# A change to a kernel

A Trainium2 kernel in Tile for eight cores. Each change is traced through the code before it is run; then its result is given, and at the end why.

## The inputs

From the reference program:

~~~python
kernel_name = 'mk_seq_postln_d1_jaxref_r8_97627a'
~~~

The reference program's inputs, by name, type and shape, before any split over the cores:

~~~text
L0_attn_x: bfloat16 [4, 512, 256]
L0_attn_Wq: bfloat16 [256, 512]
L0_attn_Wk: bfloat16 [256, 128]
L0_attn_Wv: bfloat16 [256, 128]
L0_attn_Wo: bfloat16 [512, 256]
L0_attn_lambda_q1: bfloat16 [16]
L0_attn_lambda_k1: bfloat16 [16]
L0_attn_lambda_q2: bfloat16 [16]
L0_attn_lambda_k2: bfloat16 [16]
L0_attn_gn_w: bfloat16 [512]
L0_attn_gn_b: bfloat16 [512]
L0_ffn_router_w: bfloat16 [8, 256]
L0_ffn_w_gate_up: bfloat16 [8, 256, 1024]
L0_ffn_w_down: bfloat16 [8, 512, 256]
L0_ffn_shared_gate_up: bfloat16 [256, 1024]
L0_ffn_shared_down: bfloat16 [512, 256]
~~~

## The kernel

This version passes the check below. Parts that the changes do not touch are left out, as marked.

~~~python
import ml_dtypes
import numpy as np
import concourse.bass as bass
import concourse.tile as tile
from concourse import mybir
from concourse.libnrt import PhysicalAddress, logical_to_physical_core_id
from concourse.replica_groups import get_dma_mask_from_physical
AF = mybir.ActivationFunctionType
OP = mybir.AluOpType
F32 = mybir.dt.float32
F16 = mybir.dt.float16
BF = mybir.dt.bfloat16
AX = mybir.AxisListType
ALL = [list(range(8))]
EPS = 1e-5
SAFE = 1600.0
CAP = 64
YW = 144
def input_shard_spec():
    return {
        "L0_attn_x": (("core_a", "core_b"), None, None),
        "L0_attn_Wq": (None, "hbm"),
        "L0_attn_Wk": (None, "hbm"),
        "L0_attn_Wv": (None, "hbm"),
        "L0_attn_Wo": ("hbm", None),
        "L0_attn_gn_w": ("hbm",),
        "L0_attn_gn_b": ("hbm",),
    }
def _route(arm, r):
    base = arm.logical - arm.logical % 8
    peer = PhysicalAddress.from_phys(logical_to_physical_core_id(base + r, arm.node_id_4), node_id=arm.node_id_4)
    mask = get_dma_mask_from_physical(arm.pa.phys, peer.phys)
    return dict(pid=peer.pnc, routing_id=peer.rid, dma_engine_mask=mask)
def _consts():
# ... lines 35 to 40 left out
    for tm in range(4):
# ... lines 42 to 46 left out
    iota = np.tile(np.arange(512)[None, :], (128, 1))
    e64 = np.tile(64.0 * np.tile(np.arange(8.0), 2)[None, :], (128, 1))
    pp = np.arange(128)[:, None]
    mj = np.arange(8)[None, :]
    hq = (pp // 32 == mj % 4) * (pp % 32 // 16 == mj // 4)
# ... lines 52 to 54 left out
    blk = (p[:, None] // 32 == p[None, :] // 32) / 32.0
    f = np.concatenate(
        [blk, blk / 512.0, np.tile(np.arange(8.0)[None, :], (128, 1)), np.ones((128, 128)), np.tile([[0.0, EPS]], (128, 1))], 1
# ... lines 58 to 61 left out
def kernel(tc, ins, outs):
    nc = tc.nc
    V, S, G, T = nc.vector, nc.scalar, nc.gpsimd, nc.tensor
    I = {k.replace("L0_", ""): v for k, v in ins.items()}
# ... lines 66 to 70 left out
    HW = h_np.shape[1]
    FW = f_np.shape[1]
    POOL = [mybir.EngineType.Pool]
    ENG = [mybir.EngineType.PE, mybir.EngineType.Activation, mybir.EngineType.DVE, mybir.EngineType.Pool]
# ... lines 75 to 79 left out
    ):
        def S2(shape, dt, name):
            return PS.tile(shape, dt, name=name, tag="s", bufs=2)
        def O1(shape, dt, name):
            return PS.tile(shape, dt, name=name, tag="o", bufs=3)
        xs = W.tile([128, 4, 256], BF, name="xs")
        eye_b = W.tile([128, 128], BF, name="eye_b")
        ch = W.tile([128, HW], F16, name="ch")
        cf = W.tile([128, FW], F32, name="cf")
        hx = W.tile([128, 2, 272], BF, name="hx")
        wcat = W.tile([128, 2, 272], F16, name="wcat")
        wq = W.tile([128, 2, 256], BF, name="wq")
        wqx = W.tile([128, 2, 2, 2, 4, 2, 16], BF, name="wqx")
        wk = W.tile([128, 2, 64], BF, name="wk")
        wkx = W.tile([128, 2, 4, 2, 16], BF, name="wkx")
        wv = W.tile([128, 2, 64], BF, name="wv")
        wo = W.tile([128, 2, 256], BF, name="wo")
        gw = W.tile([128, 2], BF, name="gw")
        gb = W.tile([128, 2], BF, name="gb")
        lamt = W.tile([128, 4, 16], BF, name="lamt")
        rw8 = W.tile([8, 256], BF, name="rw8")
        sgu = W.tile([128, 2, 1024], BF, name="sgu")
        sdn = W.tile([128, 4, 256], BF, name="sdn")
        wgu = [W.tile([128, 2, 1024], BF, name=f"wgu{e}") for e in range(8)]
        wdn = [W.tile([128, 4, 256], BF, name=f"wdn{e}") for e in range(8)]
        every = W.tile([128, 8, 512], BF, name="every")
        done = W.tile([128, 8, 2], BF, name="done")
        junk = W.tile([128, 512], BF, name="junk")
        junk1 = W.tile([128, 2], F32, name="junk1")
        with tc.manual_schedule(engines={mybir.EngineType.PE, mybir.EngineType.Activation, mybir.EngineType.DVE, mybir.EngineType.Pool}):
# ... lines 110 to 120 left out
            ones_b = W.tile([128, 128], BF, name="ones_b")
            V.memset(ones_b[:], 1.0)
            mhalf = W.tile([128, 2], F32, name="mhalf")
# ... lines 124 to 139 left out
            for e in range(8):
                nc.sync.dma_start(out=wgu[e][:], in_=I["ffn_w_gate_up"][e].rearrange("(k p) c -> p k c", p=128))
                nc.sync.dma_start(out=wdn[e][:], in_=I["ffn_w_down"][e].rearrange("(k p) c -> p k c", p=128))
            tq = ch[:, 0:512]
            sel = [ch[:, 512 + 128 * i : 640 + 128 * i] for i in range(4)]
            hmask = ch[:, 1024:1036]
            ones = ch[:, 1036:1164]
            eye_h = ch[:, 1164:1292]
            ustr = ch[:, 1292:1420]
            iota = ch[:, 1420:1932]
            e64 = ch[:, 1932:1948]
            blk = cf[:, 0:128]
            blks = cf[:, 128:256]
            io8 = cf[:, 256:264]
            ones_f = cf[:, 264:392]
            epsrow = cf[:, 392:394]
            wps = PS.tile([128, 512], F32, name="wps", tag="warm", bufs=1)
            def warm(n, cols=512):
                for _ in range(n):
                    T.matmul(wps[:, 0:cols], lhsT=junk[:, 0:128], rhs=junk[:, 0:cols], start=True, stop=True)
            warm(6)
            xT = W.tile([128, 2, 512], BF, name="xT")
# ... lines 162 to 186 left out
            km = W.tile([128, 512], F16, name="km")
            qall = W.tile([128, 4, 512], F16, name="qall")
            qa = [qall[:, 2 * t : 2 * t + 2, :] for t in range(2)]
            kall = W.tile([128, 4, 512], F16, name="kall")
            kr = [kall[:, 2 * t : 2 * t + 2, :] for t in range(2)]
            def qmm(t, m):
                qp = O1([128, 512], F32, "qp")
                for k in range(2):
                    T.matmul(qp[:], lhsT=wqx[:, k, t, m].rearrange("p j h d -> p (j h d)"), rhs=xT[:, k, :], start=k == 0, stop=k == 1)
                return qp
            def kproj(t, m, sg=None):
                krp = O1([128, 512], F32, "krp")
                T.matmul(krp[:], lhsT=sel[t * 2 + m], rhs=km[:], start=True, stop=True)
                if sg is None:
                    S.copy(kr[t][:, m, :], krp[:])
                else:
                    V.tensor_scalar(kr[t][:, m, :], krp[:], sg, None, op0=OP.mult)
            amax = W.tile([128, 3], F32, name="amax")
            sgm = W.tile([128, 2], F32, name="sgm")
            bx = W.tile([128, 2], F32, name="bx")
            kn = W.tile([128, 4], F32, name="kn")
            bm = W.tile([128, 20], BF, name="bm")
            def qraw(t, tile):
                for k in range(2):
                    T.matmul(tile, lhsT=wq[:, k, t * 128 : t * 128 + 128], rhs=xT[:, k, :], start=k == 0, stop=k == 1)
            def absmax(i, tile):
                V.tensor_reduce(amax[:, i : i + 1], tile, axis=AX.X, op=OP.max, apply_absolute_value=True)
            def masked(i):
                lo, n = ((0, 4), (4, 8), (12, 8))[i]
                am = amax[:, i : i + 1]
                V.scalar_tensor_tensor(bm[:, lo : lo + n], hmask[:, 8:12] if i == 0 else hmask[:, 0:8], am, am.to_broadcast([128, n]), op0=OP.mult, op1=OP.mult)
            def bound(lo, hi):
                bp = O1([128, 12], F32, "bp")
                T.matmul(bp[:, 0 : hi - lo], lhsT=ones_b[:], rhs=bm[:, lo:hi], start=True, stop=True)
                return bp
            def sigma(bp, t):
                if t == 0:
                    V.tensor_copy(kn[:], bp[:, 0:4])
                pr = K.tile([128, 2, 4], F32, name="pr")
                q0 = 4 if t == 0 else 0
                V.tensor_tensor_reduce(
                    pr[:], bp[:, q0 : q0 + 8].rearrange("p (m j) -> p m j", m=2), kn[:, 2 * t : 2 * t + 2].unsqueeze(2).to_broadcast([128, 2, 4]),
                    1.0, 0.0, OP.mult, OP.max, bx[:, t : t + 1],
                )
                V.tensor_scalar(sgm[:, t : t + 1], bx[:, t : t + 1], SAFE, None, op0=OP.is_le)
# ... lines 232 to 245 left out
            lp = W.tile([128, 2, 16], F32, name="lp")
            ls = W.tile([128, 2], F32, name="ls")
            le = W.tile([128, 2], F32, name="le")
            nlam = W.tile([128, 1], F32, name="nlam")
            lv = lamt[:].rearrange("p (a b) c -> p a b c", b=2)
            va = W.tile([128, 4, 4, 33], F16, name="va")
            va5 = va[:].rearrange("p k (t m) d -> p k t m d", m=2)
            def vproj():
                V.memset(va[:, :, :, 32:33], 1.0)
                vp = O1([128, 4, 2, 32], F32, "vp")
# ... lines 256 to 264 left out
                V.tensor_copy(va5[:, :, :, 0, 0:32], vp[:])
            def lam_v():
                V.scalar_tensor_tensor(nlam[:], le[:, 1:2], -0.2, le[:, 0:1], op0=OP.add, op1=OP.subtract)
                V.tensor_scalar(va5[:, :, :, 1, 0:32], va5[:, :, :, 0, 0:32], nlam[:], None, op0=OP.mult)
            def lam_dve():
                V.tensor_tensor(lp[:], lv[:, :, 0, :], lv[:, :, 1, :], op=OP.mult)
                V.reduce_sum(ls[:], lp[:], axis=AX.X)
            def lam_exp():
                S.activation(le[:], ls[:], AF.Exp)
            pt = {}
            late = []
            def clamp():
                p, pf, v, pat = late.pop(0)
                V.tensor_scalar(p[:], pf[:], 60000.0, None, op0=OP.min)
                G.affine_select(out=v, in_=v, pattern=pat, compare_op=OP.is_ge, fill=0.0, base=0, channel_multiplier=-1)
            def scores(t, jp, kind, m):
                first = t == 0 and m == 0 and jp == 0 and kind != "C"
                st = S2([128, 2, 512], F32, "st")
                p = PTP.tile([128, 2, 512], F16, name=f"pt{t}{jp}{kind}{m}")
                pt[t, jp, kind, m] = p
                if kind == "A":
                    parts = [(m, 0, 0, 512, 0)]
                elif kind == "B":
                    parts = [(m, 1, 128, 384, 0), (m, 3, 384, 128, 384)]
                else:
                    parts = [(0, 2, 256, 256, 0), (1, 2, 256, 256, 256)]
                for mm, kt, q0, n, c0 in parts:
                    for jj in range(2):
                        r = 32 * (2 * jp + jj)
                        T.matmul(
                            st[:, jj, c0 : c0 + n],
                            lhsT=kr[t][r : r + 32, mm, kt * 128 : kt * 128 + 128],
                            rhs=qa[t][r : r + 32, mm, q0 : q0 + n],
                            start=True,
                            stop=True,
                        )
                if kind == "A":
                    v = p[:, :, 0:128]
                    pat = [[0, 2], [1, 128]]
                elif kind == "B":
                    v = p[:].rearrange("p j (s c) -> p j s c", c=128)[:, :, 0:4:3, :]
                    pat = [[0, 2], [0, 2], [1, 128]]
                else:
                    v = p[:].rearrange("p j (s c) -> p j s c", c=256)[:, :, :, 0:128]
                    pat = [[0, 2], [0, 2], [1, 128]]
                if first:
                    pf = PTP.tile([128, 2, 512], F32, name=f"pf{kind}")
                    S.activation(pf[:], st[:], AF.Exp, scale=0.25)
                    late.append((p, pf, v, pat))
                    return
                S.activation(p[:], st[:], AF.Exp, scale=0.25)
                G.affine_select(out=v, in_=v, pattern=pat, compare_op=OP.is_ge, fill=0.0, base=0, channel_multiplier=-1)
            def pv(t, jp, m):
                o = O1([128, 2, 4, 33], F32, "o")
                A, B, C = pt[t, jp, "A", m], pt[t, jp, "B", m], pt[t, jp, "C", 0]
                for jj in range(2):
                    for q in range(4):
                        order = [kt for kt in (2, 1, 3, 0) if kt <= q] if m == 1 else list(range(q + 1))
                        for i, kt in enumerate(order):
                            if kt == 0:
                                l = A[:, jj, q * 128 : q * 128 + 128]
                            elif kt == 1:
                                l = B[:, jj, (q - 1) * 128 : q * 128]
                            elif kt == 2:
                                l = C[:, jj, m * 256 + (q - 2) * 128 : m * 256 + (q - 1) * 128]
                            else:
                                l = B[:, jj, 384:512]
                            T.matmul(o[:, jj, q, :], lhsT=l, rhs=va[:, kt, 2 * t + m, :], start=i == 0, stop=i == q)
                r = K.tile([128, 2, 4], F32, name="r")
                V.reciprocal(r[:], o[:, :, :, 32])
                d = W.tile([128, 4, 2, 32], F16, name=f"d{t}{jp}{m}")
                V.tensor_tensor(
                    d[:].rearrange("p q j d -> p j q d"), o[:, :, :, 0:32], r[:].unsqueeze(3).to_broadcast([128, 2, 4, 32]), op=OP.mult
                )
                return d
            gw8 = W.tile([128, 2], F32, name="gw8")
            gb8 = W.tile([128, 2], F32, name="gb8")
            on = W.tile([128, 2, 512], F16, name="on")
            tps = {}
            def otrans(t, jp, d0, d1):
                if (t, jp) == (1, 1):
                    tps[t, 64] = [(O1([128, 256], F32, "tpa"), 0, 256), (O1([128, 256], F32, "tpb"), 256, 512)]
                elif jp == 0:
                    tps[t, 0] = [(O1([128, 512], F32, "tp"), 0, 512)]
                lo = 64 * jp
                for tp, c0, c1 in tps.get((t, lo), tps[t, 0]):
                    for q in range(c0 // 128, c1 // 128):
                        for i, d in enumerate((d0, d1)):
                            T.matmul(
                                tp[lo : lo + 64, q * 128 - c0 : q * 128 + 128 - c0],
                                lhsT=d[:, q].rearrange("p a b -> p (a b)"),
                                rhs=eye_h,
                                start=i == 0,
                                stop=i == 1,
                            )
            gst = {}
            def gn_stats(t, lo, hi):
                parts = tps[t, lo]
                n = len(parts)
                st = K.tile([128, 2], F32, name="gst")
                gst[t, lo] = st
                bs = K.tile([128, 2, 6], F32, name="bs")
                mv = K.tile([128, 2], F32, name="mv")
                for i, (tp, c0, c1) in enumerate(parts):
                    V.bn_stats(bs[lo:hi, i, :], tp[lo:hi, :])
                V.bn_aggr(mv[lo:hi, :], bs[lo:hi, 0:n].rearrange("p a b -> p (a b)"))
                V.scalar_tensor_tensor(st[lo:hi, 1:2], mv[lo:hi, 0:1], mv[lo:hi, 0:1], mv[lo:hi, 1:2], op0=OP.mult, op1=OP.add)
                V.tensor_scalar(st[lo:hi, 0:1], mv[lo:hi, 0:1], -1.0, None, op0=OP.mult)
            def gn_apply(t, lo, hi):
                hp = O1([128, 2], F32, "hp")
                T.matmul(hp[lo:hi, :], lhsT=ones_f[0:1, lo:hi], rhs=epsrow[0:1, :], start=True, stop=False)
                T.matmul(hp[lo:hi, :], lhsT=blk[lo:hi, lo:hi], rhs=gst[t, lo][lo:hi, :], start=False, stop=True)
                hs = K.tile([128, 2], F32, name="hs")
                V.tensor_copy(hs[lo:hi, :], hp[lo:hi, :])
                pm = K.tile([128, 1], F32, name="pm")
                V.tensor_scalar(pm[lo:hi, :], hp[lo:hi, 0:1], -1.0, None, op0=OP.mult)
                nv = K.tile([128, 4], F32, name="nv")
                V.scalar_tensor_tensor(nv[lo:hi, 0:1], hs[lo:hi, 0:1], pm[lo:hi, :], hs[lo:hi, 1:2], op0=OP.mult, op1=OP.add)
                G.tensor_tensor(nv[lo:hi, 1:2], nv[lo:hi, 0:1], mhalf[lo:hi, 0:1], op=OP.pow)
                gst[t, lo, "s"] = hs, nv
            def gn_apply2(t, lo, hi, *engines):
                hs, nv = gst[t, lo, "s"]
                V.tensor_tensor(nv[lo:hi, 2:3], nv[lo:hi, 1:2], gw8[lo:hi, t : t + 1], op=OP.mult)
                V.scalar_tensor_tensor(nv[lo:hi, 3:4], hs[lo:hi, 0:1], nv[lo:hi, 2:3], gb8[lo:hi, t : t + 1], op0=OP.mult, op1=OP.add)
                sc, bi = nv[lo:hi, 2:3], nv[lo:hi, 3:4]
                for (tp, c0, c1), eng in zip(tps[t, lo], engines):
                    if eng is S:
                        S.activation(on[lo:hi, t, c0:c1], tp[lo:hi, :], AF.Identity, scale=sc, bias=bi)
                    else:
                        V.tensor_scalar(on[lo:hi, t, c0:c1], tp[lo:hi, :], sc, bi, op0=OP.mult, op1=OP.add)
            rc = W.tile([8, 256], F32, name="rc")
            rs1 = W.tile([8, 1], F32, name="rs1")
            rhl = W.tile([8, 2, 256], BF, name="rhl")
            rwT = W.tile([128, 2, 2, 8], BF, name="rwT")
            woT = W.tile([128, 2, 256], BF, name="woT")
            def router_a():
                V.reduce_sum(rs1[:], rw8[:], axis=AX.X)
                V.tensor_scalar(rs1[:], rs1[:], 1.0 / 256, None, op0=OP.mult)
                V.tensor_scalar(rc[:], rw8[:], rs1[:], None, op0=OP.subtract)
                V.tensor_copy(rhl[:, 0, :], rc[:])
                V.tensor_tensor(rhl[:, 1, :], rc[:], rhl[:, 0, :], op=OP.subtract)
            def router_b():
                rp = O1([128, 2, 2, 8], BF, "rp")
                for p in range(2):
                    for k in range(2):
                        T.transpose(rp[:, k, p, :], rhl[:, p, k * 128 : k * 128 + 128], eye_b[0:8, 0:8])
                V.tensor_copy(rwT[:], rp[:])
                V.tensor_scalar(hx[:, :, 256:272], rwT[:].rearrange("p k a b -> p k (a b)"), 0.5, None, op0=OP.mult)
                wp = O1([128, 2, 256], BF, "wp")
                for k in range(2):
                    for c in range(2):
                        T.transpose(wp[:, k, c * 128 : c * 128 + 128], wo[:, c, k * 128 : k * 128 + 128], eye_b[:])
                V.tensor_copy(woT[:], wp[:])
            def router_c():
                w2p = O1([128, 2, 8], F32, "w2p")
                for c in range(2):
                    n = 0
                    for k in range(2):
                        for p in range(2):
                            T.matmul(w2p[:, c, :], lhsT=woT[:, k, c * 128 : c * 128 + 128], rhs=rwT[:, k, p, :], start=n == 0, stop=n == 3)
                            n += 1
                w2f = W.tile([128, 2, 8], F32, name="w2f")
                V.tensor_copy(w2f[:], w2p[:])
                V.tensor_copy(wcat[:, :, 256:264], w2f[:])
                V.tensor_tensor(wcat[:, :, 264:272], w2f[:], wcat[:, :, 256:264], op=OP.subtract)
                V.tensor_copy(wcat[:, :, 0:256], wo[:])
                V.tensor_scalar(gw8[:], gw[:], 0.8, None, op0=OP.mult)
                V.tensor_scalar(gb8[:], gb[:], 0.8, None, op0=OP.mult)
# ... lines 433 to 435 left out
            N = len(units)
            dd = {}
            pvat, otat = {}, {}
            for t in range(2):
                for jp in range(2):
                    for m in range(2):
                        last = max(units.index(u) for u in ((t, jp, "A", m), (t, jp, "B", m), (t, jp, "C", 0)))
                        pvat[last + ((4, 3, 3, 2)[2 * jp + m] if t == 0 else 2)] = (t, jp, m)
                    otat[last + (5 if t + jp == 0 else 4)] = (t, jp)
            def qnext(m):
                qp = qmm(1, m)
                V.tensor_tensor(qa[1][:, m, :], qp[:], tq, op=OP.mult)
            def bnd(t):
                bps[t] = bound(*((0, 12), (12, 20))[t])
            def qraw1():
                qr = O1([128, 512], F32, "qr1")
                qraw(1, qr[:])
                absmax(2, qr[:])
                masked(2)
            flag = W.tile([1, 4], mybir.dt.int32, name="flag")
            def flag_a():
                V.tensor_reduce(bx[:, 0:1], sgm[:], axis=AX.X, op=OP.min)
                V.tensor_scalar(flag[0:1, 0:1], bx[0:1, 0:1], 0.0, None, op0=OP.is_equal)
            def k_scale():
                V.tensor_scalar(kr[0][:, 0, :], kr[0][:, 0, :], sgm[:, 0:1], None, op0=OP.mult)
            hooks = {
                0: (lambda: warm(2), lambda: bnd(0), lambda: warm(3), lambda: sigma(bps[0], 0), k_scale, lambda: kproj(0, 1, sgm[:, 0:1])),
                2: (lambda: qnext(0), lam_dve),
                3: (lambda: qnext(1), qraw1),
                4: (vproj, clamp, lam_exp),
                5: (lambda: bnd(1), lambda: sigma(bps[1], 1), clamp, lam_v),
                6: (lambda: kproj(1, 0, sgm[:, 1:2]),),
                7: (lambda: kproj(1, 1, sgm[:, 1:2]),),
                9: (flag_a, router_a),
                12: (router_b,),
                15: (router_c,),
                14: (lambda: gn_stats(0, 0, 128),),
                16: (lambda: gn_apply(0, 0, 128),),
                17: (lambda: gn_apply2(0, 0, 128, V),),
                18: (lambda: gn_stats(1, 0, 64),),
            }
            WARM = {0: (0, 0), 2: (1, 128), 3: (0, 0), 4: (1, 512), 5: (1, 512), 6: (1, 384), 7: (1, 512), 15: (0, 0)}
# ... lines 478 to 493 left out
            ysend = W.tile([128, 4, YW], F32, name="ysend")
            yr = W.tile([128, 2, 2, YW], F32, name="yr")
            chunks = [(0, 128, 0), (0, 64, 1), (64, 128, 1)]
            def x_chunk(qq=range(4)):
                for q in qq:
                    qs = slice(q * 128, q * 128 + 128)
                    for k in range(2):
                        T.matmul(yp[q // 2][:, q % 2, 0:272], lhsT=xT[:, k, qs], rhs=hx[:, k, :], start=k == 0, stop=False)
            def wo_chunk(i):
                lo, hi, t = chunks[i]
                for q in range(4):
                    qs = slice(q * 128, q * 128 + 128)
                    T.matmul(yp[q // 2][:, q % 2, 0:272], lhsT=on[lo:hi, t, qs], rhs=wcat[lo:hi, t, :], start=False, stop=i == 2)
            x_chunk((0, 1))
            gn_apply(1, 0, 64)
            d1 = pv(1, 1, 1)
            gn_apply2(1, 0, 64, S)
            x_chunk((2, 3))
            otrans(1, 1, dd[1, 1, 0], d1)
            gn_stats(1, 64, 128)
# ... lines 514 to 519 left out
            with tc.If(exact > 0):
                dfs = W.tile([128, 4, 4, 128], F16, name="dfs")
                with tc.For_i(0, 4, 1) as tm:
                    qst = K.tile([128, 512], F16, name="qst")
                    kst = K.tile([128, 512], F16, name="kst")
                    vst = K.tile([128, 4, 33], F16, name="vst")
                    V.tensor_copy(qst[:], qall[:, bass.ds(tm, 1), :].rearrange("p a c -> p (a c)"))
                    V.tensor_copy(kst[:], kall[:, bass.ds(tm, 1), :].rearrange("p a c -> p (a c)"))
                    V.tensor_copy(vst[:], va[:, :, bass.ds(tm, 1), :].rearrange("p k a c -> p k (a c)"))
                    for j in range(4):
                        r = 32 * j
                        for q in range(4):
# ... lines 532 to 534 left out
                            sf = K.tile([128, 512], F32, name="sf")
                            S.copy(sf[:, 0:n], sp[:, 0:n])
                            G.affine_select(out=sf[:, q * 128 : n], in_=sf[:, q * 128 : n], pattern=[[-1, 128]], compare_op=OP.is_ge, fill=-1e30, base=0, channel_multiplier=1)
                            nm = K.tile([128, 1], F32, name="nm")
                            V.tensor_reduce(nm[:], sf[:, 0:n], axis=AX.X, op=OP.max)
                            V.tensor_scalar(nm[:], nm[:], -0.25, None, op0=OP.mult)
                            ep = K.tile([128, 512], F16, name="ep")
# ... lines 542 to 546 left out
                            eT = K.tile([128, 512], F16, name="eT")
# ... lines 548 to 551 left out
                            ri = K.tile([128, 1], F32, name="ri")
# ... lines 553 to 562 left out
                x_chunk()
                wo_chunk(0)
                wo_chunk(1)
# ... lines 566 to 579 left out
            warm(8)
            zp = [O1([128, 256], F32, f"zp{tt}") for tt in range(2)]
            cu = O1([128, 2, 8], F32, "cu")
            T.matmul(cu[:].rearrange("p a b -> p (a b)"), lhsT=ones[0:1, :], rhs=e64[0:1, :], start=True, stop=False)
# ... lines 584 to 586 left out
            lg = W.tile([128, 2, 8], F32, name="lg")
            mx = W.tile([128, 2, 8], F32, name="mx")
            ix = W.tile([128, 2, 8], mybir.dt.uint32, name="ix")
            oh = W.tile([128, 2, 8], F16, name="oh")
            lsum = W.tile([128, 2, 16], F32, name="lsum")
            V.tensor_tensor(lsum[:], yr[:, 0, :, 128:YW], yr[:, 1, :, 128:YW], op=OP.add)
            V.tensor_tensor(lg[:], lsum[:, :, 0:8], lsum[:, :, 8:16], op=OP.add)
            for tt in range(2):
                V.max(mx[:, tt, :], lg[:, tt, :])
            for tt in range(2):
                V.max_index(ix[:, tt, :], mx[:, tt, :], lg[:, tt, :])
            V.tensor_tensor(oh[:], io8.unsqueeze(1).to_broadcast([128, 2, 8]), ix[:, :, 0:1].to_broadcast([128, 2, 8]), op=OP.is_equal)
            T.matmul(cu[:, 0, :], lhsT=ustr, rhs=oh[:, 0, :], start=False, stop=False)
            T.matmul(cu[:, 1, :], lhsT=ustr, rhs=oh[:, 1, :], start=False, stop=False)
            T.matmul(cu[:, 1, :], lhsT=ones, rhs=oh[:, 0, :], start=False, stop=True)
            def ln_stats(zz):
                b6 = K.tile([128, 2, 6], F32, name="b6")
                mv = K.tile([128, 2, 2], F32, name="lmv")
                rr = K.tile([128, 2], F32, name="rr")
                ve = K.tile([128, 2], F32, name="ve")
                nb = K.tile([128, 2], F32, name="nb")
                for tt in range(2):
                    V.bn_stats(b6[:, tt, :], zz[tt][:])
                for tt in range(2):
                    V.bn_aggr(mv[:, tt, :], b6[:, tt, :])
                V.tensor_scalar(ve[:], mv[:, :, 1], EPS, None, op0=OP.add)
                G.tensor_tensor(rr[:], ve[:], mhalf[:], op=OP.pow)
                return mv, rr, nb
            mv, rr, nb = ln_stats(zp)
            slot = W.tile([128, 2], F32, name="slot")
            sj = W.tile([128, 2, 8], F32, name="sj")
            for tt in range(2):
                V.tensor_tensor_reduce(sj[:, tt, :], cu[:, tt, :], oh[:, tt, :], 1.0, 0.0, OP.mult, OP.add, slot[:, tt : tt + 1])
            pg = W.tile([128, 2, 512], F16, name="pg")
            V.tensor_scalar(pg[:, 0, :], iota, slot[:, 0:1], None, op0=OP.is_equal)
            V.scalar_tensor_tensor(nb[:], mv[:, :, 0], -1.0, rr[:], op0=OP.mult, op1=OP.mult)
            gl = W.tile([128, 2], F32, name="gl")
            gate = W.tile([128, 2], F32, name="gate")
            V.tensor_tensor(gl[:], mx[:, :, 0], rr[:], op=OP.mult)
            xh = W.tile([128, 2, 256], F16, name="xh")
            xg_s = W.tile([128, 2, 256], F16, name="xg_s")
            for tt in range(2):
                S.activation(xh[:, tt, :], zp[tt][:], AF.Identity, scale=rr[:, tt : tt + 1], bias=nb[:, tt : tt + 1])
                if tt == 0:
                    S.activation(gate[:], gl[:], AF.Tanh, scale=0.5)
            V.tensor_scalar(pg[:, 1, :], iota, slot[:, 1:2], None, op0=OP.is_equal)
            V.tensor_scalar(gate[:], gate[:], 0.5, 0.5, op0=OP.mult, op1=OP.add)
            for tt in range(2):
                V.tensor_scalar(xg_s[:, tt, :], xh[:, tt, :], gate[:, tt : tt + 1], None, op0=OP.mult)
            warm(6)
            xhT = W.tile([128, 2, 256], F16, name="xhT")
            tpx = O1([128, 2, 256], F16, "tpx")
            for tt in range(2):
                for k in range(2):
                    T.transpose(tpx[:, k, tt * 128 : tt * 128 + 128], xh[:, tt, k * 128 : k * 128 + 128], eye_h)
            S.copy(xhT[:], tpx[:])
            xg = W.tile([128, 2, 512], F16, name="xg")
            fin = [O1([128, 256], F32, f"fin{tt}") for tt in range(2)]
            def gather():
                xgp = S2([128, 2, 512], F32, "xgp")
                for k in range(2):
                    for tt in range(2):
                        T.matmul(xgp[:, k, :], lhsT=xg_s[:, tt, k * 128 : k * 128 + 128], rhs=pg[:, tt, :], start=tt == 0, stop=tt == 1)
                V.tensor_copy(xg[:, 0, :], xgp[:, 0, :])
                S.copy(xg[:, 1, :], xgp[:, 1, :])
            for tt in range(2):
                T.matmul(fin[tt][:], lhsT=eye_h, rhs=xh[:, tt, :], start=True, stop=False)
            hsh = W.tile([128, 4, 256], BF, name="hsh")
            def shared_up(p):
                gu = S2([128, 2, 2, 256], F32, "gu")
                for w in range(2):
                    for f in range(2):
                        for k in range(2):
                            c = w * 512 + (2 * p + f) * 128
                            T.matmul(gu[:, w, f, :], lhsT=sgu[:, k, c : c + 128], rhs=xhT[:, k, :], start=k == 0, stop=k == 1)
                sg = K.tile([128, 2, 256], F32, name="sg")
                S.activation(sg[:], gu[:, 0], AF.Silu)
                V.tensor_tensor(hsh[:, 2 * p : 2 * p + 2, :], sg[:], gu[:, 1], op=OP.mult)
            def expert_up(ep):
                gu = S2([128, 2, 8, 64], F32, "gu")
                for ee in range(2):
                    e = 2 * ep + ee
                    for f in range(8):
                        for k in range(2):
                            T.matmul(gu[:, ee, f, :], lhsT=wgu[e][:, k, f * 128 : f * 128 + 128], rhs=xg[:, k, e * 64 : e * 64 + 64], start=k == 0, stop=k == 1)
                sg = K.tile([128, 2, 4, 64], F32, name="sge")
                hh = K.tile([128, 2, 4, 64], BF, name="hh")
                S.activation(sg[:], gu[:, :, 0:4, :], AF.Silu)
                V.tensor_tensor(hh[:], sg[:], gu[:, :, 4:8, :], op=OP.mult)
                return hh
            def expert_down(ep, hh):
                ys = PS.tile([128, 256], F32, name="ys", tag="warm", bufs=1)
                for f in range(4):
                    for ee in range(2):
                        T.matmul(ys[64 * ee : 64 * ee + 64, :], lhsT=hh[:, ee, f, :], rhs=wdn[2 * ep + ee][:, f, :], start=f == 0, stop=f == 3)
                yb = K.tile([128, 256], F16, name="yb")
                S.copy(yb[:], ys[:])
                return yb
            def scatter(ep, yb):
                for tt in range(2):
                    T.matmul(fin[tt][:], lhsT=pT[:, ep, tt * 128 : tt * 128 + 128], rhs=yb[:], start=False, stop=ep == 3)
# ... lines 688 to 690 left out
            pT = W.tile([128, 4, 256], F16, name="pT")
# ... lines 692 to 711 left out
            mv, rr, nb = ln_stats(fin)
            V.scalar_tensor_tensor(nb[:], mv[:, :, 0], -1.0, rr[:], op0=OP.mult, op1=OP.mult)
            ob = W.tile([128, 512], BF, name="ob")
# ... lines 715 to 729 left out
~~~

## The check

Each version is built for the chip and then run in the instruction-level simulator with its race detector on. The run must end, and the outputs must be finite and agree with the reference within bounds. A version can fail by a data race, a semaphore race, a deadlock, NaN or inf, wrong values, a read of memory that it has not written, or a refusal by the build. The simulator fills memory that was never written with NaN and refuses most reads of bytes that still belong to an earlier tile. Tile gives a tile its slot at its first write; tiles of one tag take their slots in the order in which the code first writes them, while other ready work may be reordered; a deadlock over slots is found when the kernel is built.

## Change 1, to the kernel above

~~~diff
--- before.py
+++ after.py
@@ -45,7 +45,7 @@
     eye = np.eye(128)
     ustrict = np.triu(np.ones((128, 128)), 1)
     iota = np.tile(np.arange(512)[None, :], (128, 1))
-    e64 = np.tile(64.0 * np.tile(np.arange(8.0), 2)[None, :], (128, 1))
+    e64 = np.tile(np.concatenate([64.0 * np.tile(np.arange(8.0), 2), np.zeros(8)])[None, :], (128, 1))
     pp = np.arange(128)[:, None]
     mj = np.arange(8)[None, :]
     hq = (pp // 32 == mj % 4) * (pp % 32 // 16 == mj // 4)
@@ -100,8 +100,10 @@
         rw8 = W.tile([8, 256], BF, name="rw8")
         sgu = W.tile([128, 2, 1024], BF, name="sgu")
         sdn = W.tile([128, 4, 256], BF, name="sdn")
-        wgu = [W.tile([128, 2, 1024], BF, name=f"wgu{e}") for e in range(8)]
-        wdn = [W.tile([128, 4, 256], BF, name=f"wdn{e}") for e in range(8)]
+        wgua = W.tile([128, 8, 2, 1024], BF, name="wgua")
+        wdna = W.tile([128, 8, 4, 256], BF, name="wdna")
+        wgu = [wgua[:, e] for e in range(8)]
+        wdn = [wdna[:, e] for e in range(8)]
         every = W.tile([128, 8, 512], BF, name="every")
         done = W.tile([128, 8, 2], BF, name="done")
         junk = W.tile([128, 512], BF, name="junk")
@@ -138,8 +140,8 @@
             nc.sync.dma_start(out=sgu[:], in_=I["ffn_shared_gate_up"].rearrange("(k p) c -> p k c", p=128))
             nc.sync.dma_start(out=sdn[:], in_=I["ffn_shared_down"].rearrange("(k p) c -> p k c", p=128))
             for e in range(8):
-                nc.sync.dma_start(out=wgu[e][:], in_=I["ffn_w_gate_up"][e].rearrange("(k p) c -> p k c", p=128))
-                nc.sync.dma_start(out=wdn[e][:], in_=I["ffn_w_down"][e].rearrange("(k p) c -> p k c", p=128))
+                nc.sync.dma_start(out=wgu[e], in_=I["ffn_w_gate_up"][e].rearrange("(k p) c -> p k c", p=128))
+                nc.sync.dma_start(out=wdn[e], in_=I["ffn_w_down"][e].rearrange("(k p) c -> p k c", p=128))
             tq = ch[:, 0:512]
             sel = [ch[:, 512 + 128 * i : 640 + 128 * i] for i in range(4)]
             hmask = ch[:, 1024:1036]
@@ -147,7 +149,7 @@
             eye_h = ch[:, 1164:1292]
             ustr = ch[:, 1292:1420]
             iota = ch[:, 1420:1932]
-            e64 = ch[:, 1932:1948]
+            e64 = ch[:, 1932:1956]
             blk = cf[:, 0:128]
             blks = cf[:, 128:256]
             io8 = cf[:, 256:264]
@@ -371,11 +373,10 @@
                 V.scalar_tensor_tensor(st[lo:hi, 1:2], mv[lo:hi, 0:1], mv[lo:hi, 0:1], mv[lo:hi, 1:2], op0=OP.mult, op1=OP.add)
                 V.tensor_scalar(st[lo:hi, 0:1], mv[lo:hi, 0:1], -1.0, None, op0=OP.mult)
             def gn_apply(t, lo, hi):
-                hp = O1([128, 2], F32, "hp")
-                T.matmul(hp[lo:hi, :], lhsT=ones_f[0:1, lo:hi], rhs=epsrow[0:1, :], start=True, stop=False)
-                T.matmul(hp[lo:hi, :], lhsT=blk[lo:hi, lo:hi], rhs=gst[t, lo][lo:hi, :], start=False, stop=True)
+                hp = wps[:, 0:2] if lo else O1([128, 2], F32, "hp")
+                T.matmul(hp[lo:hi, :], lhsT=blk[lo:hi, lo:hi], rhs=gst[t, lo][lo:hi, :], start=True, stop=True)
                 hs = K.tile([128, 2], F32, name="hs")
-                V.tensor_copy(hs[lo:hi, :], hp[lo:hi, :])
+                V.tensor_tensor(hs[lo:hi, :], hp[lo:hi, :], epsrow[lo:hi, :], op=OP.add)
                 pm = K.tile([128, 1], F32, name="pm")
                 V.tensor_scalar(pm[lo:hi, :], hp[lo:hi, 0:1], -1.0, None, op0=OP.mult)
                 nv = K.tile([128, 4], F32, name="nv")
@@ -400,9 +401,19 @@
             def router_a():
                 V.reduce_sum(rs1[:], rw8[:], axis=AX.X)
                 V.tensor_scalar(rs1[:], rs1[:], 1.0 / 256, None, op0=OP.mult)
-                V.tensor_scalar(rc[:], rw8[:], rs1[:], None, op0=OP.subtract)
-                V.tensor_copy(rhl[:, 0, :], rc[:])
-                V.tensor_tensor(rhl[:, 1, :], rc[:], rhl[:, 0, :], op=OP.subtract)
+                G.tensor_scalar(rc[:], rw8[:], rs1[:], None, op0=OP.subtract)
+                G.tensor_copy(rhl[:, 0, :], rc[:])
+                G.tensor_tensor(rhl[:, 1, :], rc[:], rhl[:, 0, :], op=OP.subtract)
+            def gn_affine():
+                G.tensor_scalar(gw8[:], gw[:], 0.8, None, op0=OP.mult)
+                G.tensor_scalar(gb8[:], gb[:], 0.8, None, op0=OP.mult)
+                G.tensor_copy(wcat[:, :, 0:256], wo[:])
+            def router_w():
+                wp = O1([128, 2, 256], BF, "wp")
+                for k in range(2):
+                    for c in range(2):
+                        T.transpose(wp[:, k, c * 128 : c * 128 + 128], wo[:, c, k * 128 : k * 128 + 128], eye_b[:])
+                V.tensor_copy(woT[:], wp[:])
             def router_b():
                 rp = O1([128, 2, 2, 8], BF, "rp")
                 for p in range(2):
@@ -410,11 +421,6 @@
                         T.transpose(rp[:, k, p, :], rhl[:, p, k * 128 : k * 128 + 128], eye_b[0:8, 0:8])
                 V.tensor_copy(rwT[:], rp[:])
                 V.tensor_scalar(hx[:, :, 256:272], rwT[:].rearrange("p k a b -> p k (a b)"), 0.5, None, op0=OP.mult)
-                wp = O1([128, 2, 256], BF, "wp")
-                for k in range(2):
-                    for c in range(2):
-                        T.transpose(wp[:, k, c * 128 : c * 128 + 128], wo[:, c, k * 128 : k * 128 + 128], eye_b[:])
-                V.tensor_copy(woT[:], wp[:])
             def router_c():
                 w2p = O1([128, 2, 8], F32, "w2p")
                 for c in range(2):
@@ -427,9 +433,6 @@
                 V.tensor_copy(w2f[:], w2p[:])
                 V.tensor_copy(wcat[:, :, 256:264], w2f[:])
                 V.tensor_tensor(wcat[:, :, 264:272], w2f[:], wcat[:, :, 256:264], op=OP.subtract)
-                V.tensor_copy(wcat[:, :, 0:256], wo[:])
-                V.tensor_scalar(gw8[:], gw[:], 0.8, None, op0=OP.mult)
-                V.tensor_scalar(gb8[:], gb[:], 0.8, None, op0=OP.mult)
             H0, H1 = (("A", 0), ("B", 0)), (("C", 0), ("B", 1), ("A", 1))
             units = [(0, jp, k, m) for h in (H0, H1) for jp in range(2) for k, m in h]
             units += [(1, jp, k, m) for jp in range(2) for k, m in H0 + H1]
@@ -441,7 +444,7 @@
                     for m in range(2):
                         last = max(units.index(u) for u in ((t, jp, "A", m), (t, jp, "B", m), (t, jp, "C", 0)))
                         pvat[last + ((4, 3, 3, 2)[2 * jp + m] if t == 0 else 2)] = (t, jp, m)
-                    otat[last + (5 if t + jp == 0 else 4)] = (t, jp)
+                    otat[last + ((5, 4) if t == 0 else (4, 4))[jp]] = (t, jp)
             def qnext(m):
                 qp = qmm(1, m)
                 V.tensor_tensor(qa[1][:, m, :], qp[:], tq, op=OP.mult)
@@ -459,22 +462,24 @@
             def k_scale():
                 V.tensor_scalar(kr[0][:, 0, :], kr[0][:, 0, :], sgm[:, 0:1], None, op0=OP.mult)
             hooks = {
-                0: (lambda: warm(2), lambda: bnd(0), lambda: warm(3), lambda: sigma(bps[0], 0), k_scale, lambda: kproj(0, 1, sgm[:, 0:1])),
+                0: (lambda: bnd(0), lambda: warm(4), lambda: sigma(bps[0], 0), k_scale, lambda: kproj(0, 1, sgm[:, 0:1])),
                 2: (lambda: qnext(0), lam_dve),
-                3: (lambda: qnext(1), qraw1),
-                4: (vproj, clamp, lam_exp),
-                5: (lambda: bnd(1), lambda: sigma(bps[1], 1), clamp, lam_v),
-                6: (lambda: kproj(1, 0, sgm[:, 1:2]),),
-                7: (lambda: kproj(1, 1, sgm[:, 1:2]),),
-                9: (flag_a, router_a),
+                3: (lambda: qnext(1), clamp),
+                4: (qraw1, lam_exp),
+                5: (vproj, clamp, lam_v),
+                6: (lambda: bnd(1), lambda: sigma(bps[1], 1)),
+                7: (lambda: kproj(1, 0, sgm[:, 1:2]),),
+                8: (lambda: kproj(1, 1, sgm[:, 1:2]), flag_a, router_a),
+                10: (router_w,),
+                11: (gn_affine,),
                 12: (router_b,),
-                15: (router_c,),
-                14: (lambda: gn_stats(0, 0, 128),),
-                16: (lambda: gn_apply(0, 0, 128),),
+                13: (lambda: gn_stats(0, 0, 128),),
+                15: (lambda: gn_apply(0, 0, 128),),
+                16: (router_c,),
                 17: (lambda: gn_apply2(0, 0, 128, V),),
                 18: (lambda: gn_stats(1, 0, 64),),
             }
-            WARM = {0: (0, 0), 2: (1, 128), 3: (0, 0), 4: (1, 512), 5: (1, 512), 6: (1, 384), 7: (1, 512), 15: (0, 0)}
+            WARM = {0: (0, 0), 2: (1, 128), 3: (1, 128), 4: (1, 256), 5: (1, 512), 6: (1, 512), 7: (1, 384), 12: (0, 0), 15: (0, 0), 16: (0, 0)}
             for i in range(8, N):
                 WARM.setdefault(i, (0, 0) if i in pvat and i in otat else (1, 128) if i in pvat else (1, 256))
             scores(*units[0])
@@ -504,13 +509,13 @@
                 for q in range(4):
                     qs = slice(q * 128, q * 128 + 128)
                     T.matmul(yp[q // 2][:, q % 2, 0:272], lhsT=on[lo:hi, t, qs], rhs=wcat[lo:hi, t, :], start=False, stop=i == 2)
+            d1 = pv(1, 1, 1)
             x_chunk((0, 1))
             gn_apply(1, 0, 64)
-            d1 = pv(1, 1, 1)
+            otrans(1, 1, dd[1, 1, 0], d1)
+            gn_stats(1, 64, 128)
             gn_apply2(1, 0, 64, S)
             x_chunk((2, 3))
-            otrans(1, 1, dd[1, 1, 0], d1)
-            gn_stats(1, 64, 128)
             wo_chunk(0)
             gn_apply(1, 64, 128)
             wo_chunk(1)
@@ -524,7 +529,11 @@
                     kst = K.tile([128, 512], F16, name="kst")
                     vst = K.tile([128, 4, 33], F16, name="vst")
                     V.tensor_copy(qst[:], qall[:, bass.ds(tm, 1), :].rearrange("p a c -> p (a c)"))
-                    V.tensor_copy(kst[:], kall[:, bass.ds(tm, 1), :].rearrange("p a c -> p (a c)"))
+                    selt = K.tile([128, 128], F16, name="selt")
+                    S.copy(selt[:], ch[:, 512:1024].rearrange("p (a c) -> p a c", a=4)[:, bass.ds(tm, 1), :].rearrange("p a c -> p (a c)"))
+                    kxp = O1([128, 512], F32, "kxp")
+                    T.matmul(kxp[:], lhsT=selt[:], rhs=km[:], start=True, stop=True)
+                    V.tensor_copy(kst[:], kxp[:])
                     V.tensor_copy(vst[:], va[:, :, bass.ds(tm, 1), :].rearrange("p k a c -> p k (a c)"))
                     for j in range(4):
                         r = 32 * j
@@ -560,9 +569,13 @@
                     gn_stats(t, 0, 128)
                     gn_apply(t, 0, 128)
                     gn_apply2(t, 0, 128, V)
+                for q in range(4):
+                    T.matmul(yp[q // 2][:, q % 2, 0:272], lhsT=junk[:, 0:128], rhs=junk[:, 0:272], start=False, stop=True)
                 x_chunk()
-                wo_chunk(0)
-                wo_chunk(1)
+                for q in range(4):
+                    for t in range(2):
+                        T.matmul(yp[q // 2][:, q % 2, 0:272], lhsT=on[:, t, q * 128 : q * 128 + 128], rhs=wcat[:, t, :], start=False, stop=False)
+                V.memset(on[64:128, 1, :], 0.0)
                 S.activation(junk1[:, 0:1], junk1[:, 1:2], AF.Silu)
             wo_chunk(2)
             for eng, p in ((S.copy, 0), (V.tensor_copy, 1)):
@@ -577,13 +590,14 @@
                     for q in (0, 2, 1, 3):
                         cc.remote_dma(yr[:, hf, b2, :], ysend[:, q, :], remote_sem=sem, **_route(arm, 4 * g + q))
                 cc.wait_inc(sem, 64, acquire=[yr[:]])
-            warm(8)
+            warm(5)
             zp = [O1([128, 256], F32, f"zp{tt}") for tt in range(2)]
-            cu = O1([128, 2, 8], F32, "cu")
-            T.matmul(cu[:].rearrange("p a b -> p (a b)"), lhsT=ones[0:1, :], rhs=e64[0:1, :], start=True, stop=False)
+            cu = O1([128, 3, 8], F32, "cu")
             for tt in range(2):
                 for h in range(2):
                     T.matmul(zp[tt][:], lhsT=eye_h, rhs=yr[:, h, tt, 0:128].bitcast(F16), start=h == 0, stop=h == 1)
+            T.matmul(cu[:].rearrange("p a b -> p (a b)"), lhsT=ones[0:1, :], rhs=e64[0:1, :], start=True, stop=False)
+            warm(6)
             lg = W.tile([128, 2, 8], F32, name="lg")
             mx = W.tile([128, 2, 8], F32, name="mx")
             ix = W.tile([128, 2, 8], mybir.dt.uint32, name="ix")
@@ -591,14 +605,6 @@
             lsum = W.tile([128, 2, 16], F32, name="lsum")
             V.tensor_tensor(lsum[:], yr[:, 0, :, 128:YW], yr[:, 1, :, 128:YW], op=OP.add)
             V.tensor_tensor(lg[:], lsum[:, :, 0:8], lsum[:, :, 8:16], op=OP.add)
-            for tt in range(2):
-                V.max(mx[:, tt, :], lg[:, tt, :])
-            for tt in range(2):
-                V.max_index(ix[:, tt, :], mx[:, tt, :], lg[:, tt, :])
-            V.tensor_tensor(oh[:], io8.unsqueeze(1).to_broadcast([128, 2, 8]), ix[:, :, 0:1].to_broadcast([128, 2, 8]), op=OP.is_equal)
-            T.matmul(cu[:, 0, :], lhsT=ustr, rhs=oh[:, 0, :], start=False, stop=False)
-            T.matmul(cu[:, 1, :], lhsT=ustr, rhs=oh[:, 1, :], start=False, stop=False)
-            T.matmul(cu[:, 1, :], lhsT=ones, rhs=oh[:, 0, :], start=False, stop=True)
             def ln_stats(zz):
                 b6 = K.tile([128, 2, 6], F32, name="b6")
                 mv = K.tile([128, 2, 2], F32, name="lmv")
@@ -613,33 +619,43 @@
                 G.tensor_tensor(rr[:], ve[:], mhalf[:], op=OP.pow)
                 return mv, rr, nb
             mv, rr, nb = ln_stats(zp)
+            for tt in range(2):
+                V.max(mx[:, tt, :], lg[:, tt, :])
+            for tt in range(2):
+                V.max_index(ix[:, tt, :], mx[:, tt, :], lg[:, tt, :])
+            V.tensor_tensor(oh[:], io8.unsqueeze(1).to_broadcast([128, 2, 8]), ix[:, :, 0:1].to_broadcast([128, 2, 8]), op=OP.is_equal)
+            V.scalar_tensor_tensor(nb[:], mv[:, :, 0], -1.0, rr[:], op0=OP.mult, op1=OP.mult)
+            xh = W.tile([128, 2, 256], F16, name="xh")
+            xg_s = W.tile([128, 2, 256], F16, name="xg_s")
+            gl = W.tile([128, 2], F32, name="gl")
+            gate = W.tile([128, 2], F32, name="gate")
+            S.activation(xh[:, 0, :], zp[0][:], AF.Identity, scale=rr[:, 0:1], bias=nb[:, 0:1])
+            V.tensor_scalar(xh[:, 1, :], zp[1][:], rr[:, 1:2], nb[:, 1:2], op0=OP.mult, op1=OP.add)
+            V.tensor_tensor(gl[:], mx[:, :, 0], rr[:], op=OP.mult)
+            S.activation(gate[:], gl[:], AF.Tanh, scale=0.5)
+            T.matmul(cu[:, 0, :], lhsT=ustr, rhs=oh[:, 0, :], start=False, stop=False)
+            T.matmul(cu[:, 1, :], lhsT=ustr, rhs=oh[:, 1, :], start=False, stop=False)
+            T.matmul(cu[:, 1, :], lhsT=ones, rhs=oh[:, 0, :], start=False, stop=False)
+            for tt in range(2):
+                T.matmul(cu[:, 2, :], lhsT=ones, rhs=oh[:, tt, :], start=False, stop=tt == 1)
+            warm(2)
             slot = W.tile([128, 2], F32, name="slot")
             sj = W.tile([128, 2, 8], F32, name="sj")
+            pg = W.tile([128, 2, 512], F16, name="pg")
+            xhT = W.tile([128, 2, 2, 128], F16, name="xhT")
+            for tt in range(2):
+                tpx = O1([128, 2, 128], F16, f"tpx{tt}")
+                for k in range(2):
+                    T.transpose(tpx[:, k, :], xh[:, tt, k * 128 : k * 128 + 128], eye_h)
+                (S.copy, V.tensor_copy)[tt](xhT[:, :, tt, :], tpx[:])
             for tt in range(2):
                 V.tensor_tensor_reduce(sj[:, tt, :], cu[:, tt, :], oh[:, tt, :], 1.0, 0.0, OP.mult, OP.add, slot[:, tt : tt + 1])
-            pg = W.tile([128, 2, 512], F16, name="pg")
-            V.tensor_scalar(pg[:, 0, :], iota, slot[:, 0:1], None, op0=OP.is_equal)
-            V.scalar_tensor_tensor(nb[:], mv[:, :, 0], -1.0, rr[:], op0=OP.mult, op1=OP.mult)
-            gl = W.tile([128, 2], F32, name="gl")
-            gate = W.tile([128, 2], F32, name="gate")
-            V.tensor_tensor(gl[:], mx[:, :, 0], rr[:], op=OP.mult)
-            xh = W.tile([128, 2, 256], F16, name="xh")
-            xg_s = W.tile([128, 2, 256], F16, name="xg_s")
-            for tt in range(2):
-                S.activation(xh[:, tt, :], zp[tt][:], AF.Identity, scale=rr[:, tt : tt + 1], bias=nb[:, tt : tt + 1])
-                if tt == 0:
-                    S.activation(gate[:], gl[:], AF.Tanh, scale=0.5)
-            V.tensor_scalar(pg[:, 1, :], iota, slot[:, 1:2], None, op0=OP.is_equal)
             V.tensor_scalar(gate[:], gate[:], 0.5, 0.5, op0=OP.mult, op1=OP.add)
             for tt in range(2):
+                V.tensor_scalar(pg[:, tt, :], iota, slot[:, tt : tt + 1], None, op0=OP.is_equal)
                 V.tensor_scalar(xg_s[:, tt, :], xh[:, tt, :], gate[:, tt : tt + 1], None, op0=OP.mult)
-            warm(6)
-            xhT = W.tile([128, 2, 256], F16, name="xhT")
-            tpx = O1([128, 2, 256], F16, "tpx")
-            for tt in range(2):
-                for k in range(2):
-                    T.transpose(tpx[:, k, tt * 128 : tt * 128 + 128], xh[:, tt, k * 128 : k * 128 + 128], eye_h)
-            S.copy(xhT[:], tpx[:])
+            V.tensor_reduce(slot[0:1, 0:1], cu[0:1, 2, :], axis=AX.X, op=OP.max)
+            V.tensor_scalar(flag[0:1, 1:2], slot[0:1, 0:1], CAP + 0.5, None, op0=OP.is_gt)
             xg = W.tile([128, 2, 512], F16, name="xg")
             fin = [O1([128, 256], F32, f"fin{tt}") for tt in range(2)]
             def gather():
@@ -658,7 +674,7 @@
                     for f in range(2):
                         for k in range(2):
                             c = w * 512 + (2 * p + f) * 128
-                            T.matmul(gu[:, w, f, :], lhsT=sgu[:, k, c : c + 128], rhs=xhT[:, k, :], start=k == 0, stop=k == 1)
+                            T.matmul(gu[:, w, f, :], lhsT=sgu[:, k, c : c + 128], rhs=xhT[:, k].rearrange("p a b -> p (a b)"), start=k == 0, stop=k == 1)
                 sg = K.tile([128, 2, 256], F32, name="sg")
                 S.activation(sg[:], gu[:, 0], AF.Silu)
                 V.tensor_tensor(hsh[:, 2 * p : 2 * p + 2, :], sg[:], gu[:, 1], op=OP.mult)
@@ -709,6 +725,42 @@
             y3 = expert_down(3, h3)
             scatter(2, y2)
             scatter(3, y3)
+            full = nc.values_load(flag[0:1, 1:2], engines=ENG + [mybir.EngineType.SP], min_val=0, max_val=1)
+            with tc.If(full > 0):
+                for tt in range(2):
+                    for f in range(4):
+                        T.matmul(fin[tt][:], lhsT=hsh[:, f, tt * 128 : tt * 128 + 128], rhs=sdn[:, f, :], start=f == 0, stop=False)
+                with tc.For_i(0, 8, 1) as e:
+                    wu = K.tile([128, 2, 1024], BF, name="wu", bufs=1)
+                    wd = K.tile([128, 4, 256], BF, name="wd", bufs=1)
+                    om = K.tile([128, 2], F32, name="om")
+                    S.copy(wu[:], wgua[:, bass.ds(e, 1)].rearrange("p a k c -> p (a k) c"))
+                    S.copy(wd[:], wdna[:, bass.ds(e, 1)].rearrange("p a k c -> p (a k) c"))
+                    V.tensor_copy(om[:], oh[:, :, bass.ds(e, 1)].rearrange("p t a -> p (t a)"))
+                    xm = K.tile([128, 2, 256], F16, name="xm", bufs=1)
+                    xmT = K.tile([128, 2, 256], F16, name="xmT", bufs=1)
+                    xmp = O1([128, 2, 256], F16, "xmp")
+                    for tt in range(2):
+                        V.tensor_scalar(xm[:, tt, :], xg_s[:, tt, :], om[:, tt : tt + 1], None, op0=OP.mult)
+                        for k in range(2):
+                            T.transpose(xmp[:, k, tt * 128 : tt * 128 + 128], xm[:, tt, k * 128 : k * 128 + 128], eye_h)
+                    V.tensor_copy(xmT[:], xmp[:])
+                    hm = K.tile([128, 4, 256], BF, name="hm", bufs=1)
+                    for p in range(2):
+                        gu = S2([128, 2, 2, 256], F32, "gu")
+                        for w in range(2):
+                            for f in range(2):
+                                for k in range(2):
+                                    c = w * 512 + (2 * p + f) * 128
+                                    T.matmul(gu[:, w, f, :], lhsT=wu[:, k, c : c + 128], rhs=xmT[:, k, :], start=k == 0, stop=k == 1)
+                        sg = K.tile([128, 2, 256], F32, name="sg")
+                        S.activation(sg[:], gu[:, 0], AF.Silu)
+                        V.tensor_tensor(hm[:, 2 * p : 2 * p + 2, :], sg[:], gu[:, 1], op=OP.mult)
+                    for tt in range(2):
+                        for f in range(4):
+                            T.matmul(fin[tt][:], lhsT=hm[:, f, tt * 128 : tt * 128 + 128], rhs=wd[:, f, :], start=False, stop=False)
+                for tt in range(2):
+                    T.matmul(fin[tt][:], lhsT=eye_h, rhs=xh[:, tt, :], start=False, stop=True)
             mv, rr, nb = ln_stats(fin)
             V.scalar_tensor_tensor(nb[:], mv[:, :, 0], -1.0, rr[:], op0=OP.mult, op1=OP.mult)
             ob = W.tile([128, 512], BF, name="ob")
~~~

### Trace

1. The hunks, in order.
- `e64` grows from 16 to 24 columns (zeros last), and its slice becomes `ch[:, 1932:1956]`.
- Sixteen weight tiles become `wgua` and `wdna`, with views `wgu[e]`, `wdn[e]`; the DMA targets follow.
- `gn_apply`: one matmul, into `wps[:, 0:2]` when `lo` is nonzero, else a tag "o" tile; eps is added on VectorE.
- `router_a` partly on GpSimd; new `gn_affine` and `router_w` take lines from `router_b` and `router_c`.
- `otat` expression, hooks and `WARM` rearranged.
- Tail: `pv`, `otrans`, `gn_stats(1, 64, 128)` earlier.
- Exact branch: `selt`, `kxp`, closing matmuls on `yp`, full `on` matmuls, memset.
- After the exchange: `cu` is [128, 3, 8]; LN and routing reordered; `tpx` split; `xhT` reshaped; `flag[0:1, 1:2]` written.
- New `tc.If(full > 0)` with a loop over eight experts.

2. Constants. `cu` flattened is 24 columns, and `e64[0:1, :]` is 24. `iota` ends at 1932, so `e64` is the last named slice and 1956 is the new end, with `HW = h_np.shape[1]`. The concatenation in `_consts` is left out. The zeros land on `cu[:, 2, :]`, which should hold bare counts.

3. Weights. Sizes: 8·2·1024·2 = 32 KiB for `wgua` and 8·4·256·2 = 16 KiB for `wdna`, equal to the sixteen old tiles. `wgu[e]` is [128, 2, 1024], so `wgu[e][:, k, f*128 : ...]` still indexes correctly. Each slice is written by its own DMA before its matmul, and Tile tracks the access. Nothing changes for the readers.

4. `gn_apply` values. Old: a matmul of ones by `epsrow` plus `blk`. New: `hs = hp + epsrow[lo:hi]`. `epsrow` is `cf[:, 392:394]`, tiled over 128 rows, so rows 64 to 127 hold (0, EPS). `pm` reads `hp[:, 0:1]`, where the addend is 0. One PSUM input and one SBUF input is legal on VectorE. Does `wps` collide with `warm`? Both name the same tile, so the next `warm` write waits for the two VectorE reads. The single matmul has `start=True`, so no old partial sum enters. `ys` shares tag "warm" but is first written in `expert_down`, later than every printed use of `wps`.

5. Hooks. `units` has 20 entries: t=0 takes 0 to 9, t=1 takes 10 to 19. `pvat` for t=0: 4+4=8, 6+3=9, 7+3=10, 9+2=11. `otat`: (0,0) at 6+5=11, (0,1) at 9+4=13, (1,0) at 14+4=18; the rewritten expression gives the same numbers. `gn_stats(0, 0, 128)` moves to 13, the trip of `otrans(0, 1)`. Could it read the upper half of `tp` before it is written? The loop body is left out, but `gn_stats(1, 0, 64)` already sits at 18 together with `otrans(1, 0)`, and `parts = tps[t, lo]` needs the key `(1, 0)` that in the loop only that `otrans` sets. So `otrans` precedes hooks in a trip, and 13 is safe.

6. Remaining hook order. `qraw1` at 4 writes `amax` and `bm[:, 12:20]`; `bnd(1)` and `sigma` follow at 6; `kproj(1, ...)` at 7 and 8; unit 10 is the first to use `kr[1]`. `flag_a` at 8 follows both `sigma` calls. `vproj` and then `lam_v` at 5 precede the first `pv` at 8, and `lam_exp` at 4 precedes `lam_v`. `clamp` at 3 and 5 finds the entries of units 0 and 1 in `late`. `woT` (10) and `rwT` (12) precede `router_c` (16). `gw8` and `gb8` (11) precede `gn_apply2` (17). All GpSimd operands there are in SBUF, which suits the rule in the Trainium skill, "PSUM — Partial Sum Buffer", that GpSimd cannot touch PSUM. Every moved read keeps an earlier writer.

7. Tag "o", three slots, at the tail. Live: `tp` of (1,0). `pv(1, 1, 1)` takes `o`, `gn_apply(1, 0, 64)` takes `hp`: three. `otrans(1, 1)` then needs `tpa` and `tpb` while `tp` is still held for `gn_apply2(1, 0, 64, S)`. `o` is freed by the multiply that makes `d1`, which `otrans` needs anyway; `hp` is freed by `pm`. On VectorE both come before `bn_stats` of `tpa`. That gives `tp`, `tpa`, `tpb`. `gn_apply(1, 64, 128)` then uses `wps`, so no fourth slot is asked for. `hs` and `nv` of (1,0) stay live only until `gn_apply2`, before the next `gn_apply` writes new ones.

8. Exact branch. `kxp` is one bank of tag "o", read at once by VectorE. `selt` is [128, 128] from four selector blocks, contiguous in `ch[:, 512:1024]`. The closing matmul with `start=False, stop=True` writes finite or stale sums into `yp`, and `x_chunk()` overwrites with `start=k == 0`. The loop then adds both halves of `on`, and `V.memset(on[64:128, 1, :], 0.0)` makes the later `wo_chunk(2)` add zero. The sum in `yp` has the same terms as on the plain path.

9. Slots after the exchange. First writes: `zp0`, `zp1`, `cu`, all three "o" slots. `tpx0` needs one: `zp0` is last read by the `S.activation` into `xh[:, 0, :]`, `zp1` by `V.tensor_scalar` into `xh[:, 1, :]`, both before the transposes and neither dependent on `tpx`. `tpx0` and `tpx1` take those slots. `cu` is freed by `V.tensor_reduce(slot[0:1, 0:1], cu[0:1, 2, :], ...)`. `fin0` and `fin1` then find slots freed by the two `tpx` copies and `cu`. No cycle appears between PE, ScalarE and VectorE.

10. `cu` accumulation. One `start=True` covers 24 columns; all later matmuls are `start=False`. The Trainium skill, "PSUM — Partial Sum Buffer", has one such matmul clear the bits of its whole bank, which happens once here. `cu[:, 2, :]` sums `oh` over both tiles, giving counts per expert. `ones` and `ustr` are the same operands as before.

11. Does overwriting `slot[0:1, 0:1]` spoil `pg`? The two `pg` lines precede it on VectorE and Tile orders the write after those reads. Lines after `pT` are left out; whether any reads `slot` is not shown. `flag[0:1, 1:2]` is then 0 or 1, within `min_val=0, max_val=1`.

12. `xhT` is now [128, 2, 2, 128]; `xhT[:, k]` flattened has 256 columns, token tile outer, the same order as before. The copy writes `xhT[:, :, tt, :]` from [128, 2, 128]. Shapes match.

13. `full` branch. `fin` was closed by `scatter` with `stop=ep == 3`; the first `hsh` matmul restarts it at `f == 0`, experts add, and `xh` closes. `xmp` takes the third "o" slot; `gu` is two banks of tag "s". Growth in K is about 4+2+1+1+2 = 10 KiB. Dtype pairs (bf16 weights, fp16 moving) already occur in `shared_up`. At run time the branch is entered only above 64 tokens per expert; the mean is 256/8 = 32.

14. One view stands out: `oh[:, :, bass.ds(e, 1)].rearrange("p t a -> p (t a)")`. Here `t` steps 8 elements and `a` has size 1, so the merged dimension is two elements with step 8, a legal operand. The older merge of `qall[:, bass.ds(tm, 1), :]` is contiguous. Whether the view code merges past a size-1 dimension is not shown. As an access pattern it is representable, so no fault follows from the printed lines.

15. Weighing. No certain fault was found. The remaining risks are the merged `oh` view (a build refusal) and unseen readers of `slot`. The riskiest new access is the reuse of `wps` for `hp` together with the exactly filled "o" slots; it is closed by `hp = wps[:, 0:2] if lo else O1(...)`, which keeps a fourth slot from being needed. The forecast is a pass.

Verdict before the run: it passes the check (chance of passing: 74 in 100).

### Result

The version passed the check.

## Why change 1 passed

A near version read memory that it had not written, or went out of bounds:

~~~text
concourse.bass_interp.WorkerFailure: Worker process crashed during simulation: 1 (exit code 1), 2 (exit code 1), 3 (exit code 1), 4 (exit code 1), 5 (exit code 1), 6 (exit code 1), 7 (exit code 1), 8 (exit code 1)
Worker 1 raised RuntimeError: Attempt to read data for sbuf tensor gw8_246 (id: 46) accessed memory that's uninitialized
(The other workers' errors are in this exception's `raised`, and on stderr.)
~~~

From that version to this one (the hunks that bear on the fault; 6 others are left out):

~~~diff
--- before.py
+++ after.py
@@ -402,7 +402,11 @@
                 V.reduce_sum(rs1[:], rw8[:], axis=AX.X)
                 V.tensor_scalar(rs1[:], rs1[:], 1.0 / 256, None, op0=OP.mult)
-                V.tensor_scalar(rc[:], rw8[:], rs1[:], None, op0=OP.subtract)
-                V.tensor_copy(rhl[:, 0, :], rc[:])
-                V.tensor_tensor(rhl[:, 1, :], rc[:], rhl[:, 0, :], op=OP.subtract)
+                G.tensor_scalar(rc[:], rw8[:], rs1[:], None, op0=OP.subtract)
+                G.tensor_copy(rhl[:, 0, :], rc[:])
+                G.tensor_tensor(rhl[:, 1, :], rc[:], rhl[:, 0, :], op=OP.subtract)
+            def gn_affine():
+                G.tensor_scalar(gw8[:], gw[:], 0.8, None, op0=OP.mult)
+                G.tensor_scalar(gb8[:], gb[:], 0.8, None, op0=OP.mult)
+                G.tensor_copy(wcat[:, :, 0:256], wo[:])
             def router_w():
                 wp = O1([128, 2, 256], BF, "wp")
@@ -430,7 +434,4 @@
                 V.tensor_copy(wcat[:, :, 256:264], w2f[:])
                 V.tensor_tensor(wcat[:, :, 264:272], w2f[:], wcat[:, :, 256:264], op=OP.subtract)
-                V.tensor_copy(wcat[:, :, 0:256], wo[:])
-                V.tensor_scalar(gw8[:], gw[:], 0.8, None, op0=OP.mult)
-                V.tensor_scalar(gb8[:], gb[:], 0.8, None, op0=OP.mult)
             H0, H1 = (("A", 0), ("B", 0)), (("C", 0), ("B", 1), ("A", 1))
             units = [(0, jp, k, m) for h in (H0, H1) for jp in range(2) for k, m in h]
@@ -462,21 +463,22 @@
                 V.tensor_scalar(kr[0][:, 0, :], kr[0][:, 0, :], sgm[:, 0:1], None, op0=OP.mult)
             hooks = {
-                0: (lambda: warm(2), lambda: bnd(0), lambda: warm(3), lambda: sigma(bps[0], 0), k_scale, lambda: kproj(0, 1, sgm[:, 0:1])),
+                0: (lambda: bnd(0), lambda: warm(4), lambda: sigma(bps[0], 0), k_scale, lambda: kproj(0, 1, sgm[:, 0:1])),
                 2: (lambda: qnext(0), lam_dve),
-                3: (lambda: qnext(1), qraw1),
-                4: (vproj, clamp, lam_exp),
-                5: (lambda: bnd(1), lambda: sigma(bps[1], 1), clamp, lam_v),
-                6: (lambda: kproj(1, 0, sgm[:, 1:2]),),
-                7: (lambda: kproj(1, 1, sgm[:, 1:2]),),
-                9: (flag_a, router_a),
+                3: (lambda: qnext(1), clamp),
+                4: (qraw1, lam_exp),
+                5: (vproj, clamp, lam_v),
+                6: (lambda: bnd(1), lambda: sigma(bps[1], 1)),
+                7: (lambda: kproj(1, 0, sgm[:, 1:2]),),
+                8: (lambda: kproj(1, 1, sgm[:, 1:2]), flag_a, router_a),
                 10: (router_w,),
+                11: (gn_affine,),
+                12: (router_b,),
                 13: (lambda: gn_stats(0, 0, 128),),
-                14: (router_b,),
                 15: (lambda: gn_apply(0, 0, 128),),
-                16: (lambda: gn_apply2(0, 0, 128, V),),
-                17: (router_c,),
+                16: (router_c,),
+                17: (lambda: gn_apply2(0, 0, 128, V),),
                 18: (lambda: gn_stats(1, 0, 64),),
             }
-            WARM = {0: (0, 0), 2: (1, 128), 3: (0, 0), 4: (1, 512), 5: (1, 512), 6: (1, 384), 7: (1, 512), 15: (0, 0)}
+            WARM = {0: (0, 0), 2: (1, 128), 3: (1, 128), 4: (1, 256), 5: (1, 512), 6: (1, 512), 7: (1, 384), 12: (0, 0), 15: (0, 0), 16: (0, 0)}
             for i in range(8, N):
                 WARM.setdefault(i, (0, 0) if i in pvat and i in otat else (1, 128) if i in pvat else (1, 256))
~~~

The easiest break was the order of `gw8` and `gb8`. `gn_apply2(0, 0, 128, V)` reads `gw8[lo:hi, t : t + 1]`, and Tile can only tie a read to a write that the code traces earlier.

Here hook `11: (gn_affine,)` holds `G.tensor_scalar(gw8[:], gw[:], 0.8, None, op0=OP.mult)` and the `gb8` line, six trips before `17: (lambda: gn_apply2(0, 0, 128, V),)`.

The near version kept those writes in `router_c`, at hook 17, while `gn_apply2` stood at 16. The read was traced one trip before the only write. The message, "sbuf tensor gw8_246 ... uninitialized", names that tensor; likely the reader is the multiply into `nv[lo:hi, 2:3]`, the first use of `gw8`, though the message names no instruction. The kernel before the change was safe because `router_c` stood at 15 and `gn_apply2` at 17.

The rule comes from the code and the message: the writer must be traced before the first reader. The `wcat` columns moved alongside are also safe: `gn_affine` at 11 and `router_c` at 16 precede `wo_chunk(0)`. `gn_affine` touches only SBUF, as the PSUM page requires of GpSimd.

On a chip. No chip run of this version is shown, and a pass in the simulator leaves that open.

The trace in hindsight. The forecast was right. Step 6 decided it: "`gw8` and `gb8` (11) precede `gn_apply2` (17)" is the order that the near version lacked.

Step 15 is false in "keeps a fourth slot from being needed": at `gn_apply(1, 64, 128)`, `tp` has had its last read in `gn_apply2(1, 0, 64, S)`, so `tpa`, `tpb` and an "o" tile `hp` would be three. The "so" in step 7's "so no fourth slot is asked for" rests on the same wrong reason. Step 15 also ranked this above the `gw8` order.

The result settles the merged `oh` view of step 14 as far as the build goes, and step 11's doubt about later readers of `slot` as far as the run goes. Steps 2, 5 and 11 touched left-out lines; step 5's inference from the `tps` key holds. Whether the run entered either conditional branch is not shown.

To carry over. When setup writes and their readers move between numbered hooks, list for each tensor the trip of its first write and of its first read, and check that the write comes earlier in trace order.
